# A change to a kernel

A Trainium2 kernel in Tile for eight cores. Each change is traced through the code before it is run; then its result is given, and at the end why.

## The inputs

From the reference program:

~~~python
kernel_name = 'mk_flamingo_gated_d1_seqx_r4_e72141'
~~~

The reference program's inputs, by name, type and shape, before any split over the cores:

~~~text
x: bfloat16 [8, 512, 256]
ctx_512: bfloat16 [8, 1601, 128]
g_xattn: bfloat16 [1]
g_ffn: bfloat16 [1]
L0_xattn_Wk: bfloat16 [256, 256]
L0_xattn_bk: bfloat16 [256]
L0_xattn_Wq: bfloat16 [256, 256]
L0_xattn_bq: bfloat16 [256]
L0_xattn_Wv: bfloat16 [256, 256]
L0_xattn_bv: bfloat16 [256]
L0_xattn_Wck: bfloat16 [128, 256]
L0_xattn_bck: bfloat16 [256]
L0_xattn_Wcq: bfloat16 [256, 256]
L0_xattn_bcq: bfloat16 [256]
L0_xattn_Wcv: bfloat16 [128, 256]
L0_xattn_bcv: bfloat16 [256]
L0_xattn_Wp: bfloat16 [256, 256]
L0_xattn_bp: bfloat16 [256]
L0_ffn_router_W: bfloat16 [2, 256, 6]
L0_ffn_router_b: bfloat16 [2, 6]
L0_ffn_gate_bias: bfloat16 [2, 6]
L0_ffn_exp_Wup: bfloat16 [6, 256, 256]
L0_ffn_exp_bup: bfloat16 [6, 256]
L0_ffn_exp_Wg: bfloat16 [6, 256, 256]
L0_ffn_exp_bg: bfloat16 [6, 256]
L0_ffn_exp_Wdown: bfloat16 [6, 256, 256]
L0_ffn_exp_bdown: bfloat16 [6, 256]
L0_ffn_share_Wup: bfloat16 [256, 512]
L0_ffn_share_bup: bfloat16 [512]
L0_ffn_share_Wg: bfloat16 [256, 256]
L0_ffn_share_bg: bfloat16 [256]
L0_ffn_share_Wdown: bfloat16 [256, 256]
L0_ffn_share_bdown: bfloat16 [256]
L0_ffn_norm_w: bfloat16 [2, 256]
~~~

## The kernel

This version passes the check below.

~~~python
import concourse.bass as bass
from concourse import mybir
BF = mybir.dt.bfloat16
F32 = mybir.dt.float32
I32 = mybir.dt.int32
H16 = mybir.dt.float16
F32R = mybir.dt.float32r
AF = mybir.ActivationFunctionType
OP = mybir.AluOpType
AX = mybir.AxisListType
PSUM = bass.MemoryType.PSUM
T = 512
NK = 1601
NKT = 13
SAFE2 = (60.0 / 0.25) ** 2
H = 16
E = 6
def input_shard_spec():
    b = ("core_a", "core_b", "hbm")
    return {"x": (b, None, None), "ctx_512": (b, None, None)}
def kernel(tc, ins, outs):
    nc = tc.nc
    out = outs[0]
    ctxs = []
    def pool(**kw):
        c = tc.tile_pool(**kw)
        p = c.__enter__()
        ctxs.append(c)
        return p
    cst = pool(name="cst", bufs=1)
    wrk = pool(name="wrk", bufs=2)
    pp = pool(name="pp", bufs=5)
    ps_s = pool(name="ps_s", bufs=2, space=PSUM)
    ps_a = pool(name="ps_a", bufs=1, space=PSUM)
    ps_m = pool(name="ps_m", bufs=2, space=PSUM)
    def mm_tile(shape, dt=F32):
        return ps_m.tile(shape, dt, name="mm", tag="mm")
    ident = cst.tile([128, 128], BF, name="ident")
    nc.gpsimd.memset(ident[:], 0.0)
    nc.gpsimd.affine_select(out=ident[:], in_=ident[:], compare_op=OP.not_equal, fill=1.0, base=0,
                            pattern=[[-1, 128]], channel_multiplier=1)
    rows1 = cst.tile([8, 128], BF, name="rows1")
    ctx_sb = cst.tile([128, NKT, 128], BF, name="ctx_sb")
    nc.vector.memset(ctx_sb[:, 12, :], 0.0)
    identh = cst.tile([128, 128], H16, name="identh")
    nc.gpsimd.memset(identh[:], 0.0)
    nc.gpsimd.affine_select(out=identh[:], in_=identh[:], compare_op=OP.not_equal, fill=1.0, base=0,
                            pattern=[[-1, 128]], channel_multiplier=1)
    ones_r = cst.tile([1, 128], H16, name="ones_r")
    nc.vector.memset(ones_r[:], 1.0)
    zrow = cst.tile([1, 512], BF, name="zrow")
    nc.vector.memset(zrow[:], 0.0)
    blk = cst.tile([128, 8], F32, name="blk")
    nc.vector.tensor_reduce(blk[:], ident[:].rearrange("p (a b) -> p a b", b=16), op=OP.add, axis=AX.X)
    blkw = cst.tile([128, 216], BF, name="blkw")
    nc.gpsimd.memset(blkw[:], 0.0)
    ones32 = cst.tile([32, 128], BF, name="ones32")
    nc.vector.memset(ones32[:], 1.0)
    ysB = cst.tile([128, 2, 256], H16, name="ysB")
    x_sb = cst.tile([128, 4, 256], BF, name="x_sb")
    xv = ins["x"][0, :, :].rearrange("(t p) c -> p t c", p=128)
    nc.sync.dma_start(out=x_sb[:, 0:2, :], in_=xv[:, 0:2, :])
    cv = ins["ctx_512"][0, :, :]
    def load_w(name, rows=256, cols=256, eng=None):
        t = cst.tile([128, rows // 128, cols], BF, name="w_" + name)
        (eng or nc.sync).dma_start(out=t[:], in_=ins[name][:, :].rearrange("(c p) n -> p c n", p=128))
        return t
    cvt = cv[0:1536, :].rearrange("(t p) c -> p t c", p=128)
    nc.sync.dma_start(out=ctx_sb[:, 0:4, :], in_=cvt[:, 0:4, :])
    wck = load_w("L0_xattn_Wck", rows=128, eng=nc.scalar)
    wcq = load_w("L0_xattn_Wcq", eng=nc.scalar)
    for i, n in enumerate(("bq", "bcq", "bk", "bck")):
        nc.scalar.dma_start(out=rows1[2 * i:2 * i + 2, :], in_=ins["L0_xattn_" + n][:].rearrange("(g p) -> g p", g=2))
    wcv = load_w("L0_xattn_Wcv", rows=128)
    for t in range(4, 12, 4):
        nc.sync.dma_start(out=ctx_sb[:, t:t + 4, :], in_=cvt[:, t:t + 4, :])
    nc.sync.dma_start(out=ctx_sb[0:65, 12, :], in_=cv[1536:1601, :])
    wq = load_w("L0_xattn_Wq")
    wk = load_w("L0_xattn_Wk")
    wv = load_w("L0_xattn_Wv")
    nc.sync.dma_start(out=x_sb[:, 2:4, :], in_=xv[:, 2:4, :])
    wp = load_w("L0_xattn_Wp")
    rows2 = cst.tile([34, 128], BF, name="rows2")
    ld = nc.sync.dma_start
    ld(out=rows2[0:12, :], in_=ins["L0_ffn_exp_bup"][:, :].rearrange("e (c p) -> (e c) p", p=128))
    ld(out=rows2[12:24, :], in_=ins["L0_ffn_exp_bg"][:, :].rearrange("e (c p) -> (e c) p", p=128))
    ld(out=rows2[24:28, :], in_=ins["L0_ffn_share_bup"][:].rearrange("(c p) -> c p", p=128))
    ld(out=rows2[28:30, :], in_=ins["L0_ffn_share_bg"][:].rearrange("(c p) -> c p", p=128))
    ld(out=rows2[30:32, :], in_=ins["L0_xattn_bv"][:].rearrange("(c p) -> c p", p=128))
    ld(out=rows2[32:34, :], in_=ins["L0_xattn_bcv"][:].rearrange("(c p) -> c p", p=128))
    bprow = cst.tile([1, 256], BF, name="bprow")
    ld(out=bprow[:], in_=ins["L0_xattn_bp"][:].unsqueeze(0))
    bdn = cst.tile([8, 256], BF, name="bdn")
    ld(out=bdn[0:6, :], in_=ins["L0_ffn_exp_bdown"][:, :])
    ld(out=bdn[6:7, :], in_=ins["L0_ffn_share_bdown"][:].unsqueeze(0))
    ld(out=bdn[7:8, :], in_=ins["L0_ffn_share_bdown"][:].unsqueeze(0))
    gts = cst.tile([128, 2], BF, name="gts")
    ld(out=gts[:, 0:1], in_=ins["g_xattn"][:].partition_broadcast(128))
    ld(out=gts[:, 1:2], in_=ins["g_ffn"][:].partition_broadcast(128))
    rbb = cst.tile([128, 2, 2, 6], BF, name="rbb")
    ld(out=rbb[:, :, 0, :], in_=ins["L0_ffn_router_b"][:, :].partition_broadcast(128))
    ld(out=rbb[:, :, 1, :], in_=ins["L0_ffn_gate_bias"][:, :].partition_broadcast(128))
    nwb = cst.tile([128, 2, 256], BF, name="nwb")
    ld(out=nwb[:], in_=ins["L0_ffn_norm_w"][:, :].partition_broadcast(128))
    rw = cst.tile([128, 2, 2, 6], BF, name="rw")
    ld(out=rw[:], in_=ins["L0_ffn_router_W"][:, :, :].rearrange("j (c p) e -> p j c e", p=128))
    pt = mm_tile([128, 16], BF)
    nc.tensor.transpose(pt[:, 0:8], rows1[:], ident[0:8, 0:8])
    bqk = cst.tile([128, 8], F32, name="bqk")
    nc.vector.tensor_copy(bqk[:], pt[:, 0:8])
    def rsqrt(dst, src, n, tag):
        hb = wrk.tile([128, n], F32, name="rs_h", tag="rs_h" + tag)
        nc.vector.tensor_scalar(hb[:], src, -0.5, None, op0=OP.mult)
        i = wrk.tile([128, n], I32, name="rs_i", tag="rs_i" + tag)
        nc.vector.tensor_scalar(i[:], src.bitcast(I32), 1, None, op0=OP.logical_shift_right)
        nc.vector.tensor_scalar(i[:], i[:], -1.0, float(0x5F3759DF), op0=OP.mult, op1=OP.add)
        y = i[:].bitcast(F32)
        for it in range(2):
            t = wrk.tile([128, n], F32, name="rs_t", tag="rs_t" + tag)
            nc.vector.tensor_tensor(t[:], y, y, op=OP.mult)
            nc.vector.tensor_tensor(t[:], t[:], hb[:], op=OP.mult)
            o = dst if it == 1 else wrk.tile([128, n], F32, name="rs_y", tag="rs_y" + tag)[:]
            nc.vector.scalar_tensor_tensor(o, t[:], 1.5, y, op0=OP.add, op1=OP.mult)
            y = o
    def layernorm(dsts, srcs, tag):
        n = len(srcs)
        mv = wrk.tile([128, n, 2], F32, name="ln_mv", tag="ln_mv" + tag)
        for i in range(n):
            st = wrk.tile([128, 6], F32, name="ln_st", tag="ln_st")
            nc.vector.bn_stats(st[:], srcs[i])
            nc.vector.bn_aggr(mv[:, i, :], st[:])
        ve = wrk.tile([128, n], F32, name="ln_ve", tag="ln_ve" + tag)
        nc.vector.tensor_scalar(ve[:], mv[:, :, 1], 1e-5, None, op0=OP.add)
        r = wrk.tile([128, n], F32, name="ln_r", tag="ln_r" + tag)
        rsqrt(r[:], ve[:], n, tag)
        for i in range(n):
            nc.vector.tensor_scalar(dsts[i], srcs[i], mv[:, i, 0:1], r[:, i:i + 1], op0=OP.subtract, op1=OP.mult)
    xn = cst.tile([128, 4, 256], H16, name="xn")
    xnT = cst.tile([128, 2, T], H16, name="xnT")
    def ln_half(ch, eng):
        ts = range(2 * ch, 2 * ch + 2)
        layernorm([xn[:, t, :] for t in ts], [x_sb[:, t, :] for t in ts], "a")
        ptx = mm_tile([128, 2, 256], H16)
        for c in range(2):
            for u, t in enumerate(ts):
                nc.tensor.transpose(ptx[:, c, 128 * u:128 * u + 128], xn[:, t, 128 * c:128 * c + 128], identh[:])
        eng(xnT[:, :, 256 * ch:256 * ch + 256], ptx[:])
    ctxT = cst.tile([128, NKT * 128], BF, name="ctxT")
    def ctx_t(q, eng):
        n = 4 if q < 3 else 1
        ptx = mm_tile([128, 512], BF)
        for t in range(n):
            nc.tensor.transpose(ptx[:, 128 * t:128 * t + 128], ctx_sb[:, 4 * q + t, :], ident[:])
        eng(ctxT[:, 512 * q:512 * q + 128 * n], ptx[:, 0:128 * n])
    ctx_t(0, nc.scalar.copy)
    ln_half(0, nc.vector.tensor_copy)
    identf = cst.tile([128, 128], F32, name="identf")
    nc.gpsimd.tensor_copy(identf[:], identh[:])
    nc.gpsimd.tensor_copy(blkw[:, 104:112], blk[:])
    nc.gpsimd.memset(ysB[:], 0.0)
    def vec_bias(dst, src, col):
        nc.vector.tensor_scalar(dst, src, bqk[:, col:col + 1], None, op0=OP.add)
    def act_bias(dst, src, col):
        nc.scalar.activation(dst, src, AF.Identity, bias=bqk[:, col:col + 1])
    qz = {k: [cst.tile([128, 2, 8, 256], H16, name=f"qz{k}{G}") for G in range(2)] for k in "sc"}
    kT = {"s": [cst.tile([128, T], H16, name=f"kT{G}") for G in range(2)],
          "c": [cst.tile([128, NKT * 128], H16, name=f"ckT{G}") for G in range(2)]}
    for G in range(2):
        nc.gpsimd.memset(kT["c"][G][:, NK:], 0.0)
    vS = cst.tile([128, 4, H, 17], H16, name="vS")
    vC = cst.tile([128, NKT, H, 17], H16, name="vC")
    nc.gpsimd.memset(vS[:, :, :, 16], 1.0)
    nc.gpsimd.memset(vC[:, :, :, 16], 1.0)
    qraw = {k: [cst.tile([128, T], H16, name=f"q{k}{G}") for G in range(2)] for k in "sc"}
    def proj_x(w, G, ch, bi, dst, evac=None):
        p = mm_tile([128, 256])
        for c in range(2):
            nc.tensor.matmul(p[:], w[:, c, 128 * G:128 * G + 128], xnT[:, c, 256 * ch:256 * ch + 256],
                             start=(c == 0), stop=(c == 1))
        (evac or vec_bias)(dst[:, 256 * ch:256 * ch + 256], p[:], bi + G)
    def proj_q(kind, G, ch, evac=None):
        w, bi = (wq, 0) if kind == "s" else (wcq, 2)
        proj_x(w, G, ch, bi, qraw[kind][G], evac)
    def mask_q(kind, G, ch, heads):
        for h in heads:
            nc.vector.tensor_scalar(qz[kind][G][:, ch, h, :], qraw[kind][G][:, 256 * ch:256 * ch + 256],
                                    blk[:, h:h + 1], None, op0=OP.mult)
    def proj_k(G, ch, evac=None):
        proj_x(wk, G, ch, 4, kT["s"][G], evac)
    def proj_ck(G, q, evac=None):
        n = 512 if q < 3 else NK - 1536
        p = mm_tile([128, 512])
        nc.tensor.matmul(p[:, 0:n], wck[:, 0, 128 * G:128 * G + 128], ctxT[:, 512 * q:512 * q + n], start=True, stop=True)
        (evac or vec_bias)(kT["c"][G][:, 512 * q:512 * q + n], p[:, 0:n], 6 + G)
    def proj_vs(ch):
        t = 2 * ch
        p = mm_tile([128, 2, 256])
        for u in range(2):
            for c in range(2):
                nc.tensor.matmul(p[:, u, :], xnT[:, c, 128 * (t + u):128 * (t + u) + 128], wv[:, c, :],
                                 start=(c == 0), stop=(c == 1))
        nc.vector.tensor_copy(vS[:, t:t + 2, :, 0:16], p[:].rearrange("p t (h d) -> p t h d", d=16))
    def proj_vc(t):
        m = min(2, NKT - t)
        p = mm_tile([128, 2, 256])
        for u in range(m):
            nc.tensor.matmul(p[:, u, :], ctxT[:, 128 * (t + u):128 * (t + u) + 128], wcv[:, 0, :], start=True, stop=True)
        nc.vector.tensor_copy(vC[:, t:t + m, :, 0:16], p[:, 0:m, :].rearrange("p t (h d) -> p t h d", d=16))
    def need_scores(kind, kt):
        if kind == "c" and kt % 4 == 0:
            if kt == 0:
                proj_q("c", 0, 0, act_bias)
                mask_q("c", 0, 0, range(4))
                proj_ck(0, 0, act_bias)
                ctx_t(1, nc.vector.tensor_copy)
            else:
                if kt < 12:
                    ctx_t(kt // 4 + 1, nc.vector.tensor_copy)
                proj_ck(0, kt // 4)
        elif kind == "s" and kt == 0:
            proj_q("s", 0, 0)
            mask_q("s", 0, 0, range(4))
            proj_k(0, 0)
    def need_pv(kind, kt):
        if kind == "c" and kt % 2 == 0:
            proj_vc(kt)
        elif kind == "s" and kt == 0:
            proj_vs(0)
    flag_i = cst.tile([1, 1], I32, name="flag_i")
    flag_m = cst.tile([128, 1], I32, name="flag_m")
    flag_v = []
    def phase_a_fill():
        yield
        yield
        weight_loads()
        mask_q("c", 0, 0, range(4, 8))
        yield
        proj_q("c", 1, 0)
        mask_q("c", 1, 0, range(4))
        yield
        proj_ck(1, 0)
        yield
        mask_q("c", 1, 0, range(4, 8))
        yield
        for q in range(1, 4):
            proj_ck(1, q)
            yield
        proj_q("s", 1, 0)
        mask_q("s", 1, 0, range(4))
        yield
        proj_k(1, 0)
        mask_q("s", 1, 0, range(4, 8))
        yield
        ln_half(1, nc.vector.tensor_copy)
        yield
        mask_q("s", 0, 0, range(4, 8))
        yield
        for kind in "cs":
            for G in range(2):
                proj_q(kind, G, 1)
                yield
        for G in range(2):
            proj_k(G, 1)
            yield
        proj_vs(1)
        yield
        pieces = [qraw["s"][0][:], qraw["s"][1][:], qraw["c"][0][:], qraw["c"][1][:], kT["s"][0][:], kT["s"][1][:]]
        for q in range(4):
            n = 512 if q < 3 else NK - 1536
            for G in range(2):
                pieces.append(kT["c"][G][:, 512 * q:512 * q + n])
        npc = len(pieces)
        pn = ps_a.tile([8 * npc, 512], F32, name="pn", tag="z")
        sqs = {}
        masks = [(k, G, hs) for k in "cs" for G in range(2) for hs in (range(4), range(4, 8))]
        for i in range(npc + 2):
            if i < npc:
                sq = wrk.tile([128, 512], BF, name="sq", tag="sq", bufs=3)
                n = pieces[i].shape[-1]
                nc.gpsimd.tensor_tensor(sq[:, 0:n], pieces[i], pieces[i], op=OP.mult)
                sqs[i] = (sq, n)
            if i < len(masks):
                mask_q(masks[i][0], masks[i][1], 1, masks[i][2])
            if i >= 2:
                sq, n = sqs.pop(i - 2)
                o = 8 * (i - 2)
                nc.tensor.matmul(pn[:, 0:n], blkw[:, 104 - o:104 - o + 8 * npc], sq[:, 0:n], start=(i == 2),
                                 stop=(i == npc + 1), skip_group_check=True)
            yield
        nm = wrk.tile([8 * npc, 1], F32, name="nm", tag="nm", bufs=1)
        nc.vector.tensor_reduce(nm[:], pn[:], op=OP.max, axis=AX.X)
        p = mm_tile([1, 8 * npc])
        nc.tensor.matmul(p[:], nm[:], identf[0:8 * npc, 0:8 * npc], start=True, stop=True)
        yield
        row = wrk.tile([1, 14, 8], F32, name="nrow", tag="nrow", bufs=1)
        nc.vector.tensor_copy(row[:, 0:npc, :].rearrange("p a b -> p (a b)"), p[:])
        for i in (8, 10, 12):
            nc.vector.tensor_tensor(row[:, 6:8, :], row[:, 6:8, :], row[:, i:i + 2, :], op=OP.max)
        nc.vector.tensor_tensor(row[:, 0:4, :], row[:, 0:4, :], row[:, 4:8, :], op=OP.mult)
        f1 = wrk.tile([1, 2], BF, name="f1", tag="f1", bufs=1)
        f2 = wrk.tile([1, 1], F32, name="f2", tag="f2", bufs=1)
        nc.vector.tensor_reduce(f2[:], row[:, 0:4, :], op=OP.max, axis=AX.XY)
        nc.vector.tensor_scalar(f2[:], f2[:], SAFE2, None, op0=OP.is_le)
        nc.vector.tensor_scalar(f1[:, 0:1], f2[:], -1.0, 1.0, op0=OP.mult, op1=OP.add)
        nc.vector.tensor_copy(flag_i[:], f1[:, 0:1])
        p = mm_tile([128, 1])
        nc.tensor.matmul(p[:], ones32[0:1, :], f1[:, 0:1], start=True, stop=True)
        nc.vector.tensor_copy(flag_m[:], p[:])
        yield
    bff = cst.tile([128, 34], F32, name="bff")
    bfh = cst.tile([128, 34], F32, name="bfh")
    brow = cst.tile([1, 256], H16, name="brow")
    tg = cst.tile([128, 2], F32, name="tg")
    rwf = cst.tile([128, 2, 2, 6], F32, name="rwf")
    def ffn_prep():
        pt = mm_tile([128, 64], BF)
        nc.tensor.transpose(pt[:, 0:34], rows2[:], ident[0:34, 0:34])
        nc.vector.tensor_copy(bff[:], pt[:, 0:34])
        nc.vector.tensor_scalar(bfh[:], bff[:], 0.5, None, op0=OP.mult)
        yield
        bvs = cst.tile([128, 2], H16, name="bvs")
        nc.vector.tensor_tensor(bvs[:], bff[:, 30:32], bff[:, 32:34], op=OP.add)
        pb = mm_tile([1, 256])
        for c in range(2):
            nc.tensor.matmul(pb[:], bvs[:, c:c + 1], wp[:, c, :], start=(c == 0), stop=(c == 1))
        nc.vector.tensor_tensor(brow[:], pb[:], bprow[:], op=OP.add)
        yield
        nc.scalar.activation(tg[:], gts[:], AF.Tanh)
        nc.gpsimd.tensor_copy(rwf[:], rw[:])
        yield
    def tile_r(name, cols=256):
        return cst.tile([128, 2, cols], F32R, name="w_" + name)
    def load_r(t, name):
        nc.gpsimd.tensor_copy(t[0:1, 0, 0:1], kT["c"][0][0:1, 512:513])
        nc.gpsimd.dma_start(out=t[:], in_=ins[name][:, :].rearrange("(c p) n -> p c n", p=128))
    swup = tile_r("swup", 512)
    swg = tile_r("swg")
    swd = tile_r("swd")
    swdh = tile_r("swdh")
    ew = {}
    for n in ("Wup", "Wg", "Wdown"):
        ew[n] = [cst.tile([128, 2, 256], F32R, name=f"e{n}{e}") for e in range(E)]
    sel = cst.tile([8, 8, 128], H16, name="sel")
    def weight_loads():
        load_r(swup, "L0_ffn_share_Wup")
        load_r(swg, "L0_ffn_share_Wg")
        load_r(swd, "L0_ffn_share_Wdown")
        nc.gpsimd.tensor_scalar(swdh[:], swd[:].bitcast(F32), 0.5, None, op0=OP.mult)
        for e in range(E):
            for n in ("Wup", "Wg", "Wdown"):
                t = ew[n][e]
                nc.gpsimd.tensor_copy(t[0:1, 0, 0:1], kT["c"][0][0:1, 512:513])
                nc.gpsimd.dma_start(out=t[:], in_=ins["L0_ffn_exp_" + n][e, :, :].rearrange("(c p) n -> p c n", p=128))
        nc.gpsimd.memset(sel[:], 0.0)
        nc.gpsimd.affine_select(out=sel[:], in_=sel[:], compare_op=OP.not_equal, fill=1.0, base=0,
                                pattern=[[-1, 8], [0, 128]], channel_multiplier=1)
    every = cst.tile([128, 1, 8, 512], BF, name="every")
    def attention(ch, y, mT=None, first=False):
        q0, W, nt = 256 * ch, 256, 2
        blocks = [("c", kt, q0, W) for kt in range(NKT)]
        for kt in range((q0 + W) // 128):
            qs = max(q0, kt * 128)
            blocks.append(("s", kt, qs, q0 + W - qs))
        items = [(g, *b) for g in range(4) for b in blocks]
        scs, accs = {}, {}
        def scores(i):
            g, kind, kt, qs, w = items[i]
            if first and g == 0:
                need_scores(kind, kt)
            G, hb = g // 2, 4 * (g % 2)
            sc = ps_s.tile([128, 4, 256], F32, name="sc", tag="sc")
            kk = kT[kind][G][:, 128 * kt:128 * kt + 128]
            qq = qz[kind][G][:, ch, :, qs - q0:qs - q0 + w]
            if mT is None:
                for j in range(0, 4, 2):
                    nc.tensor.matmul(sc[:, j:j + 2, 0:w], kk, qq[:, hb + j:hb + j + 2, :], start=True, stop=True)
            else:
                for j in range(4):
                    r = 16 * (kind == "c") + 4 * g + j
                    mrow = wrk.tile([32, 256], BF, name="mrow", tag="mrow")
                    nc.vector.tensor_scalar(mrow[:, 0:w], mT[:, qs:qs + w], identf[0:32, r:r + 1], None, op0=OP.mult)
                    nc.tensor.matmul(sc[:, j, 0:w], kk, qq[:, hb + j, :], start=True, stop=False)
                    nc.tensor.matmul(sc[:, j, 0:w], ones32[:], mrow[:, 0:w], start=False, stop=True)
            scs[i] = sc
        def exps(i):
            g, kind, kt, qs, w = items[i]
            sc = scs.pop(i)
            p = pp.tile([128, 4, 256], BF, name="p", tag="p")
            nc.scalar.activation(p[:, :, 0:w], sc[:, :, 0:w], AF.Exp, scale=0.25)
            if kind == "s" and kt * 128 >= q0:
                nc.gpsimd.affine_select(out=p[:, :, 0:128], in_=p[:, :, 0:128],
                                        pattern=[[0, 4], [1, 128]], base=0, channel_multiplier=-1,
                                        compare_op=OP.is_ge, fill=0.0)
            return p
        def pv(i, p):
            g, kind, kt, qs, w = items[i]
            if first and g == 0:
                need_pv(kind, kt)
            if i % len(blocks) == 0:
                acc = ps_a.tile([128, nt, 2, 4, 17], F32, name="acc", tag="acc")
                ncol = nt * 2 * 4 * 17
                nc.tensor.matmul(acc[:].rearrange("p a b c d -> p (a b c d)"), zrow[:, 0:128], zrow[:, 0:ncol],
                                 start=True, stop=False, skip_group_check=True)
                accs[g] = acc
            acc = accs[g]
            rows = 65 if (kind == "c" and kt == 12) else 128
            v = vS if kind == "s" else vC
            for j in range(4):
                for u in range(w // 128):
                    qt = (qs - q0) // 128 + u
                    nc.tensor.matmul(acc[:, qt, 0 if kind == "s" else 1, j, :],
                                     p[0:rows, j, 128 * u:128 * u + 128],
                                     v[0:rows, kt, 4 * g + j, :],
                                     start=False, stop=False, skip_group_check=True)
            if i % len(blocks) == len(blocks) - 1:
                rc = wrk.tile([128, nt * 8], F32, name="rc", tag="rc")
                af = acc[:].rearrange("p a b c d -> p (a b c) d")
                nc.vector.reciprocal(rc[:], af[:, :, 16])
                ym = wrk.tile([128, nt, 2, 64], F32, name="ym", tag="ym")
                nc.vector.tensor_tensor(ym[:].rearrange("p a b (c d) -> p (a b c) d", d=16), af[:, :, 0:16],
                                        rc[:].unsqueeze(2).to_broadcast([128, nt * 8, 16]), op=OP.mult)
                nc.gpsimd.tensor_tensor(y[:, :, 64 * g:64 * g + 64], ym[:, :, 0, :], ym[:, :, 1, :], op=OP.add)
        scores(0)
        scores(1)
        for i in range(len(items)):
            p = exps(i)
            if i + 2 < len(items):
                scores(i + 2)
            pv(i, p)
            yield
    def row_max():
        mT = cst.tile([32, T], BF, name="mT")
        for qt in range(4):
            m = wrk.tile([128, 32], F32, name="mx", tag="mx", bufs=1)
            for h in range(16):
                G = h // 8
                lq = {k: qz[k][G][:, qt // 2, h % 8, 128 * (qt % 2):128 * (qt % 2) + 128] for k in "sc"}
                n = 128 * qt + 128
                sc = ps_s.tile([128, 4, 256], F32, name="sc", tag="sc")
                s1 = sc[:].rearrange("p a b -> p (a b)")
                nc.tensor.matmul(s1[:, 0:n], lq["s"], kT["s"][G][:, 0:n], start=True, stop=True)
                st = wrk.tile([128, 512], F32, name="mst", tag="yz", bufs=1)
                nc.vector.tensor_copy(st[:, 0:n], s1[:, 0:n])
                nc.gpsimd.affine_select(out=st[:, n - 128:n], in_=st[:, n - 128:n], pattern=[[-1, 128]], base=0,
                                        channel_multiplier=1, compare_op=OP.is_ge, fill=-3.0e38)
                nc.vector.tensor_reduce(m[:, h:h + 1], st[:, 0:n], op=OP.max, axis=AX.X)
                mc = wrk.tile([128, 4], F32, name="mxc", tag="mxc")
                for q in range(4):
                    nq = 512 if q < 3 else NK - 1536
                    if q % 2 == 0:
                        sc = ps_s.tile([128, 4, 256], F32, name="sc", tag="sc")
                        s1 = sc[:].rearrange("p a b -> p (a b)")
                    o = 512 * (q % 2)
                    nc.tensor.matmul(s1[:, o:o + nq], lq["c"], kT["c"][G][:, 512 * q:512 * q + nq], start=True, stop=True)
                    nc.vector.tensor_reduce(mc[:, q:q + 1], s1[:, o:o + nq], op=OP.max, axis=AX.X)
                nc.vector.tensor_reduce(m[:, 16 + h:17 + h], mc[:], op=OP.max, axis=AX.X)
            mb = wrk.tile([128, 32], BF, name="mxb", tag="mxb", bufs=1)
            nc.vector.tensor_scalar(mb[:], m[:], -1.0, None, op0=OP.mult)
            pm = mm_tile([32, 128], BF)
            nc.tensor.transpose(pm[:], mb[:], ident[:])
            nc.vector.tensor_copy(mT[:, 128 * qt:128 * qt + 128], pm[:])
        return mT
    def attn_post(q0, y, res):
        W, nt = 256, 2
        yT = wrk.tile([128, 2, W], H16, name="yT", tag="yT")
        pty = mm_tile([128, 2, W], H16)
        for u in range(nt):
            for c in range(2):
                nc.tensor.transpose(pty[:, c, 128 * u:128 * u + 128], y[:, u, 128 * c:128 * c + 128], identh[:])
        nc.vector.tensor_copy(yT[:], pty[:])
        x1 = wrk.tile([128, nt, 256], F32, name="x1", tag="x1")
        for u in range(nt):
            po = mm_tile([128, 256])
            for c in range(2):
                nc.tensor.matmul(po[:], yT[:, c, 128 * u:128 * u + 128], wp[:, c, :], start=(c == 0), stop=False)
            nc.tensor.matmul(po[:], ones_r[:], brow[:], start=False, stop=True)
            nc.vector.scalar_tensor_tensor(x1[:, u, :], po[:], tg[:, 0:1], x_sb[:, q0 // 128 + u, :],
                                           op0=OP.mult, op1=OP.add)
        xf = wrk.tile([128, nt, 256], F32, name="xf", tag="xf")
        layernorm([xf[:, u, :] for u in range(nt)], [x1[:, u, :] for u in range(nt)], "b")
        res.append((x1, xf))
    def to_T(xf, W):
        nt = W // 128
        xfT = wrk.tile([128, 2, W], F32, name="xfT", tag="xfT", bufs=1)
        xfR = wrk.tile([128, 2, W], F32R, name="xfR", tag="xfR", bufs=1)
        ptx = mm_tile([128, 2, W])
        for u in range(nt):
            for c in range(2):
                nc.tensor.transpose(ptx[:, c, 128 * u:128 * u + 128], xf[:, u, 128 * c:128 * c + 128], identf[:])
        nc.vector.tensor_copy(xfR[:], ptx[:])
        nc.scalar.copy(xfT[:], ptx[:])
        return xfT, xfR
    def ffn(x1, xf, q0, W, ob, tail):
        nt = W // 128
        for j in range(2):
            xfT, xfR = to_T(xf, W)
            pg = mm_tile([128, nt, 8])
            for u in range(nt):
                for c in range(2):
                    nc.tensor.matmul(pg[:, u, 0:6], xfT[:, c, 128 * u:128 * u + 128], rwf[:, j, c, :],
                                     start=(c == 0), stop=(c == 1))
            yield
            gb = wrk.tile([128, nt, 2, 8], F32, name="gb", tag="gb")
            nc.vector.memset(gb[:, :, :, 6:8], -1e30)
            nc.vector.tensor_tensor(gb[:, :, 0, 0:6], pg[:, :, 0:6],
                                    rbb[:, j, 0, :].unsqueeze(1).to_broadcast([128, nt, 6]), op=OP.add)
            nc.vector.tensor_tensor(gb[:, :, 1, 0:6], gb[:, :, 0, 0:6],
                                    rbb[:, j, 1, :].unsqueeze(1).to_broadcast([128, nt, 6]), op=OP.add)
            m8 = wrk.tile([128, nt, 8], F32, name="m8", tag="m8")
            selw = wrk.tile([128, nt, 6], F32, name="selw", tag="selw")
            gm = wrk.tile([128, nt, 6], F32, name="gm", tag="gm")
            sm = wrk.tile([128, nt], F32, name="sm", tag="sm")
            wb = wrk.tile([128, nt, 8], H16, name="wb", tag="wb")
            for u in range(nt):
                nc.vector.max(m8[:, u, :], gb[:, u, 1, :])
                nc.vector.tensor_scalar(selw[:, u, :], gb[:, u, 1, 0:6], m8[:, u, 1:2], 0.5, op0=OP.is_ge, op1=OP.mult)
            nc.vector.tensor_tensor(gm[:], selw[:], gb[:, :, 0, 0:6], op=OP.mult)
            nc.vector.tensor_reduce(sm[:], gm[:], op=OP.add, axis=AX.X)
            nc.vector.tensor_tensor(gm[:], gb[:, :, 0, 0:6], sm[:].unsqueeze(2).to_broadcast([128, nt, 6]), op=OP.subtract)
            nc.scalar.activation(gm[:], gm[:], AF.Tanh)
            nc.vector.scalar_tensor_tensor(wb[:, :, 0:6], gm[:], 1.0, selw[:], op0=OP.add, op1=OP.mult)
            nc.vector.memset(wb[:, :, 6:8], 1.0)
            ptw = mm_tile([8, W], H16)
            for u in range(nt):
                nc.tensor.transpose(ptw[:, 128 * u:128 * u + 128], wb[:, u, :], identh[:])
            wT = wrk.tile([8, W], H16, name="wT", tag="wT")
            nc.vector.tensor_copy(wT[:], ptw[:])
            yield
            wB = wrk.tile([128, E, W], F32, name="wB", tag="wB", bufs=1)
            for e in range(0, E, 2):
                pw = mm_tile([128, 2, W])
                for u in range(2):
                    nc.tensor.matmul(pw[:, u, :], sel[:, e + u, :], wT[:], start=True, stop=True)
                if tail:
                    nc.scalar.copy(wB[:, e:e + 2, :], pw[:])
                else:
                    nc.vector.tensor_scalar(wB[:, e:e + 2, :], pw[:], 0.5, None, op0=OP.mult)
            yield
            z = ps_a.tile([128, nt, 256], F32, name="z", tag="z")
            nc.tensor.matmul(z[:].rearrange("p a b -> p (a b)"), zrow[:, 0:128], zrow[:, 0:nt * 256],
                             start=True, stop=False, skip_group_check=True)
            for u in range(nt):
                nc.tensor.matmul(z[:, u, :], wT[:, 128 * u:128 * u + 128], bdn[:], start=False, stop=False,
                                 skip_group_check=True)
            def wsel(e):
                if e < E:
                    return (lambda hc, ic: ew["Wup"][e][:, hc, 128 * ic:128 * ic + 128],
                            lambda ic, jc: ew["Wg"][e][:, ic, 128 * jc:128 * jc + 128],
                            lambda ic: ew["Wdown"][e][:, ic, :], 2 * e, 12 + 2 * e)
                q = e - E
                return (lambda hc, ic: swup[:, hc, 256 * q + 128 * ic:256 * q + 128 * ic + 128],
                        lambda ic, jc: swg[:, ic, 128 * jc:128 * jc + 128],
                        lambda ic: (swd if tail else swdh)[:, ic, :], 24 + 2 * q, 28)
            def stage_up(e):
                up, gw, dn, bu, bg = wsel(e)
                if tail:
                    sct = ps_s.tile([128, 4, 256], F32, name="sc", tag="sc")
                    ph = sct[:, 0:2, :]
                    pgt = sct[:, 2:4, :]
                else:
                    ph = mm_tile([128, 2, W])[:]
                    pgt = None
                for ic in range(2):
                    for hc in range(2):
                        nc.tensor.matmul(ph[:, ic, :], up(hc, ic), xfR[:, hc, :], start=(hc == 0), stop=(hc == 1))
                hb = wrk.tile([128, 2, W], F32R, name="hb", tag="hb", bufs=3)
                for ic in range(2):
                    nc.vector.tensor_scalar(hb[:, ic, :], ph[:, ic, :], bff[:, bu + ic:bu + ic + 1], None, op0=OP.add)
                hw = None
                if tail and e < E:
                    hw = wrk.tile([128, 2, W], F32, name="gh", tag="gh", bufs=2)
                    nc.gpsimd.tensor_tensor(hw[:], hb[:].bitcast(F32), wB[:, e, :].unsqueeze(1).to_broadcast([128, 2, W]),
                                            op=OP.mult)
                return hb, pgt, hw
            def stage_gate(e, hb, pgt, hw):
                up, gw, dn, bu, bg = wsel(e)
                if pgt is None:
                    pgt = mm_tile([128, 2, W])[:]
                for jc in range(2):
                    for ic in range(2):
                        nc.tensor.matmul(pgt[:, jc, :], gw(ic, jc), hb[:, ic, :], start=(ic == 0), stop=(ic == 1))
                sg = wrk.tile([128, 2, W], F32, name="sg", tag="sg", bufs=2)
                av = wrk.tile([128, 2, W], F32R, name="av", tag="av", bufs=3)
                wbe = wB[:, e, :].unsqueeze(1).to_broadcast([128, 2, W]) if e < E else None
                if tail:
                    for jc in range(2):
                        nc.scalar.activation(sg[:, jc, :], pgt[:, jc, :], AF.Silu, bias=bff[:, bg + jc:bg + jc + 1])
                    nc.vector.tensor_tensor(av[:], sg[:], hw[:] if e < E else hb[:].bitcast(F32), op=OP.mult)
                else:
                    gh = wrk.tile([128, 2, W], F32, name="gh", tag="gh", bufs=2)
                    for jc in range(2):
                        nc.scalar.activation(sg[:, jc, :], pgt[:, jc, :], AF.Tanh, bias=bfh[:, bg + jc:bg + jc + 1], scale=0.5)
                        nc.vector.scalar_tensor_tensor(gh[:, jc, :], pgt[:, jc, :], bff[:, bg + jc:bg + jc + 1],
                                                       hb[:, jc, :].bitcast(F32), op0=OP.add, op1=OP.mult)
                    if e < E:
                        nc.gpsimd.tensor_tensor(gh[:], gh[:], wbe, op=OP.mult)
                    nc.vector.scalar_tensor_tensor(av[:], sg[:], 1.0, gh[:], op0=OP.add, op1=OP.mult)
                return av
            def stage_down(e, av):
                up, gw, dn, bu, bg = wsel(e)
                for u in range(nt):
                    for ic in range(2):
                        nc.tensor.matmul(z[:, u, :], av[:, ic, 128 * u:128 * u + 128], dn(ic), start=False,
                                         stop=False, skip_group_check=True)
            order = [6, 7, 0, 1, 2, 3, 4, 5]
            hbs, avs = {}, {}
            for i in range(len(order) + 2):
                if i < 8:
                    hbs[i] = stage_up(order[i])
                    yield
                if 1 <= i < 9:
                    avs[i - 1] = stage_gate(order[i - 1], *hbs.pop(i - 1))
                    yield
                if i >= 2:
                    stage_down(order[i - 2], avs.pop(i - 2))
                    yield
            yz = wrk.tile([128, nt, 256], F32, name="yz", tag="yz", bufs=1)
            nc.vector.tensor_tensor(yz[:], z[:], xf[:], op=OP.add)
            mv = wrk.tile([128, nt, 2], F32, name="rm_mv", tag="rm_mv")
            for u in range(nt):
                st = wrk.tile([128, 6], F32, name="rm_st", tag="rm_st")
                nc.vector.bn_stats(st[:], yz[:, u, :])
                nc.vector.bn_aggr(mv[:, u, :], st[:])
            ms = wrk.tile([128, nt], F32, name="ms", tag="ms")
            nc.vector.tensor_tensor(ms[:], mv[:, :, 0], mv[:, :, 0], op=OP.mult)
            nc.vector.scalar_tensor_tensor(ms[:], ms[:], 1e-6, mv[:, :, 1], op0=OP.add, op1=OP.add)
            r = wrk.tile([128, nt], F32, name="rm_r", tag="rm_r")
            rsqrt(r[:], ms[:], nt, "c")
            xf = wrk.tile([128, nt, 256], F32, name="xf2", tag=f"xf2{j}", bufs=1)
            for u in range(nt):
                nc.vector.scalar_tensor_tensor(xf[:, u, :], yz[:, u, :], r[:, u:u + 1], nwb[:, j, :],
                                               op0=OP.mult, op1=OP.mult)
        for u in range(nt):
            nc.vector.scalar_tensor_tensor(ob[:, 256 * u:256 * u + 256], xf[:, u, :], tg[:, 1:2], x1[:, u, :],
                                           op0=OP.mult, op1=OP.add)
    def gather(ob, slot, q0, W):
        nt = W // 128
        ev = every[:, slot, :, 0:nt * 256]
        with tc.collective(replica_groups=[list(range(8))], shared_outs=[ev], sems=1) as cc:
            (recv,) = cc.sems
            cc.remote_dma_broadcast_einops(ev, ob[:], remote_sem=recv, repeat="R p f -> S p R f")
            cc.wait_inc(recv, 16, acquire=[ev])
        for b in range(8):
            nc.sync.dma_start(out=out[b, q0:q0 + W, :].rearrange("(u p) c -> p u c", p=128),
                              in_=ev[:, b, :].rearrange("p (u c) -> p u c", c=256))
    def weave(main, fill, ratio):
        credit = 0.0
        alive = True
        for _ in main:
            credit += ratio
            while alive and credit >= 1.0:
                credit -= 1.0
                try:
                    next(fill)
                except StopIteration:
                    alive = False
        if alive:
            for _ in fill:
                pass
    def chain(*gs):
        for g in gs:
            yield from g
    r = []
    y0 = cst.tile([128, 2, 256], H16, name="y0")
    y1 = cst.tile([128, 2, 256], H16, name="y1")
    weave(attention(0, y0, first=True), chain(phase_a_fill(), ffn_prep()), 0.75)
    fl = nc.values_load(flag_i[0:1, 0:1], min_val=0, max_val=1)
    tc.mark_branch_hint_location("safe")
    with tc.If(fl > 0, label="safe", preferred_fallthrough_block=False):
        mT = row_max()
        for _ in attention(0, y0, mT):
            pass
        for _ in attention(1, ysB, mT):
            pass
    attn_post(0, y0, r)
    obs = [cst.tile([128, 512], BF, name=f"ob{i}") for i in range(2)]
    weave(attention(1, y1), ffn(r[0][0], r[0][1], 0, 256, obs[0], False), 0.85)
    gather(obs[0], 0, 0, 256)
    nc.vector.copy_predicated(y1[:], flag_m[:].unsqueeze(2).to_broadcast([128, 2, 256]), ysB[:])
    attn_post(256, y1, r)
    for _ in ffn(r[1][0], r[1][1], 256, 256, obs[1], True):
        pass
    gather(obs[1], 0, 256, 256)
    for c in reversed(ctxs):
        c.__exit__(None, None, None)
~~~

## The check

Each version is built for the chip and then run in the instruction-level simulator with its race detector on. The run must end, and the outputs must be finite and agree with the reference within bounds. A version can fail by a data race, a semaphore race, a deadlock, NaN or inf, wrong values, a read of memory that it has not written, or a refusal by the build. The simulator fills memory that was never written with NaN and refuses most reads of bytes that still belong to an earlier tile. Tile gives a tile its slot at its first write; tiles of one tag take their slots in the order in which the code first writes them, while other ready work may be reordered; a deadlock over slots is found when the kernel is built.

## Change 1, to the kernel above

~~~diff
--- before.py
+++ after.py
@@ -230,9 +230,6 @@
     flag_m = cst.tile([128, 1], I32, name="flag_m")
     flag_v = []
     def phase_a_fill():
-        yield
-        yield
-        weight_loads()
         mask_q("c", 0, 0, range(4, 8))
         yield
         proj_q("c", 1, 0)
@@ -307,6 +304,8 @@
         nc.tensor.matmul(p[:], ones32[0:1, :], f1[:, 0:1], start=True, stop=True)
         nc.vector.tensor_copy(flag_m[:], p[:])
         yield
+        flag_v.append(nc.values_load(flag_i[0:1, 0:1], min_val=0, max_val=1))
+        yield
     bff = cst.tile([128, 34], F32, name="bff")
     bfh = cst.tile([128, 34], F32, name="bfh")
     brow = cst.tile([1, 256], H16, name="brow")
@@ -330,9 +329,10 @@
         yield
     def tile_r(name, cols=256):
         return cst.tile([128, 2, cols], F32R, name="w_" + name)
-    def load_r(t, name):
-        nc.gpsimd.tensor_copy(t[0:1, 0, 0:1], kT["c"][0][0:1, 512:513])
-        nc.gpsimd.dma_start(out=t[:], in_=ins[name][:, :].rearrange("(c p) n -> p c n", p=128))
+    def load_r(t, name, e=None):
+        src = ins[name][:, :] if e is None else ins[name][e, :, :]
+        nc.gpsimd.tensor_copy(t[0:1, 0, 0:1], kT["c"][0][0:1, 0:1])
+        nc.gpsimd.dma_start(out=t[:], in_=src.rearrange("(c p) n -> p c n", p=128))
     swup = tile_r("swup", 512)
     swg = tile_r("swg")
     swd = tile_r("swd")
@@ -343,17 +343,21 @@
     sel = cst.tile([8, 8, 128], H16, name="sel")
     def weight_loads():
         load_r(swup, "L0_ffn_share_Wup")
+        yield
         load_r(swg, "L0_ffn_share_Wg")
+        yield
         load_r(swd, "L0_ffn_share_Wdown")
-        nc.gpsimd.tensor_scalar(swdh[:], swd[:].bitcast(F32), 0.5, None, op0=OP.mult)
+        yield
         for e in range(E):
             for n in ("Wup", "Wg", "Wdown"):
-                t = ew[n][e]
-                nc.gpsimd.tensor_copy(t[0:1, 0, 0:1], kT["c"][0][0:1, 512:513])
-                nc.gpsimd.dma_start(out=t[:], in_=ins["L0_ffn_exp_" + n][e, :, :].rearrange("(c p) n -> p c n", p=128))
-        nc.gpsimd.memset(sel[:], 0.0)
-        nc.gpsimd.affine_select(out=sel[:], in_=sel[:], compare_op=OP.not_equal, fill=1.0, base=0,
-                                pattern=[[-1, 8], [0, 128]], channel_multiplier=1)
+                load_r(ew[n][e], "L0_ffn_exp_" + n, e)
+                yield
+            if e == 0:
+                nc.gpsimd.tensor_scalar(swdh[:], swd[:].bitcast(F32), 0.5, None, op0=OP.mult)
+                nc.gpsimd.memset(sel[:], 0.0)
+                nc.gpsimd.affine_select(out=sel[:], in_=sel[:], compare_op=OP.not_equal, fill=1.0, base=0,
+                                        pattern=[[-1, 8], [0, 128]], channel_multiplier=1)
+                yield
     every = cst.tile([128, 1, 8, 512], BF, name="every")
     def attention(ch, y, mT=None, first=False):
         q0, W, nt = 256 * ch, 256, 2
@@ -643,28 +647,37 @@
         for b in range(8):
             nc.sync.dma_start(out=out[b, q0:q0 + W, :].rearrange("(u p) c -> p u c", p=128),
                               in_=ev[:, b, :].rearrange("p (u c) -> p u c", c=256))
-    def weave(main, fill, ratio):
-        credit = 0.0
-        alive = True
+    def weave(main, *fills):
+        fills = [[g, ratio, -ratio * start] for g, ratio, start in fills]
         for _ in main:
-            credit += ratio
-            while alive and credit >= 1.0:
-                credit -= 1.0
-                try:
-                    next(fill)
-                except StopIteration:
-                    alive = False
-        if alive:
-            for _ in fill:
-                pass
+            for f in fills:
+                if f[0] is None:
+                    continue
+                f[2] += f[1]
+                while f[2] >= 1.0 and f[0] is not None:
+                    f[2] -= 1.0
+                    try:
+                        next(f[0])
+                    except StopIteration:
+                        f[0] = None
+        for f in fills:
+            if f[0] is not None:
+                for _ in f[0]:
+                    pass
     def chain(*gs):
         for g in gs:
             yield from g
     r = []
     y0 = cst.tile([128, 2, 256], H16, name="y0")
     y1 = cst.tile([128, 2, 256], H16, name="y1")
-    weave(attention(0, y0, first=True), chain(phase_a_fill(), ffn_prep()), 0.75)
-    fl = nc.values_load(flag_i[0:1, 0:1], min_val=0, max_val=1)
+    def post_ffn():
+        attn_post(0, y0, r)
+        yield
+        yield from ffn(r[0][0], r[0][1], 0, 256, obs[0], False)
+    PE, POOL = mybir.EngineType.PE, mybir.EngineType.Pool
+    with tc.manual_schedule(engines={PE, POOL}):
+        weave(attention(0, y0, first=True), (ffn_prep(), 0.2, 8), (phase_a_fill(), 1.0, 0), (weight_loads(), 0.5, 3))
+    fl = flag_v[0]
     tc.mark_branch_hint_location("safe")
     with tc.If(fl > 0, label="safe", preferred_fallthrough_block=False):
         mT = row_max()
@@ -672,9 +685,9 @@
             pass
         for _ in attention(1, ysB, mT):
             pass
-    attn_post(0, y0, r)
     obs = [cst.tile([128, 512], BF, name=f"ob{i}") for i in range(2)]
-    weave(attention(1, y1), ffn(r[0][0], r[0][1], 0, 256, obs[0], False), 0.85)
+    with tc.manual_schedule(engines={PE}):
+        weave(attention(1, y1), (post_ffn(), 0.85, 0))
     gather(obs[0], 0, 0, 256)
     nc.vector.copy_predicated(y1[:], flag_m[:].unsqueeze(2).to_broadcast([128, 2, 256]), ysB[:])
     attn_post(256, y1, r)
~~~

### Trace

1. Hunks in the diff's order.
 - `phase_a_fill` head: two bare `yield`s and `weight_loads()` are removed.
 - `phase_a_fill` tail: `flag_v.append(nc.values_load(flag_i...))` and a `yield` are added.
 - `load_r`: takes `e`; its gate read moves from `kT["c"][0]` column 512 to column 0.
 - `weight_loads`: becomes a generator; `swdh` and `sel` are written after the `e == 0` loads.
 - `weave`: takes several fills, each (generator, ratio, start).
 - Driver: `post_ffn`, `manual_schedule` for PE and Pool, new ratios, `fl = flag_v[0]`; `attn_post(0, ...)` moves inside the second weave.
 - No tile shape or pool size changes.

2. Pacing of the new `weave`. Each fill starts with credit `-ratio * start` and gains `ratio` at each yield of `main`.
 - `(phase_a_fill(), 1.0, 0)`: credit 0, then 1.0 after trip i=0, so call n of this generator runs right after trip i = n-1.
 - `(weight_loads(), 0.5, 3)`: credit starts at -1.5 and reaches 1.0 at the fifth yield, after i=4. It has 3 + 18 + 1 = 22 yielding steps, the last near yield 47.
 - `(ffn_prep(), 0.2, 8)`: credit starts at -1.6; its first call comes at about yield 13 or 14.
 - `attention(0)` yields 4 groups x (13 + 2) = 60 times, so all three finish inside it.

3. Does `load_r` gate on written bytes? `kT["c"][0][0:1, 0:1]` is written by `proj_ck(0, 0, act_bias)` in `need_scores("c", 0)`, which `scores(0)` issues before the main loop. The first `load_r` is traced after i=4. This closes at `scores(0)`. The copy writes an F32R tile from H16 on GpSimd in SBUF, with the same operand types as before; only the column moves.

4. Is `swdh` still made from loaded data? `nc.gpsimd.tensor_scalar(swdh[:], swd[:].bitcast(F32), ...)` comes after `load_r(swd, ...)` in the code, so its dependency on the DMA is recorded. Pool in code order merely blocks until that load lands, and the load waits on nothing behind it in Pool. `sel` and `swdh` are first read in `ffn`, in the second weave. Closed.

5. Order of `phase_a_fill` against `need_scores`. The removal of two empty yields and the ratio of 1.0 instead of 0.75 make the fill run earlier, so each call must be checked against its producer. Calls of the new generator:
 - call 1: `mask_q("c", 0, 0, range(4, 8))`
 - call 2: `proj_q("c", 1, 0)` and a mask
 - call 3: `proj_ck(1, 0)`
 - call 4: `mask_q("c", 1, 0, range(4, 8))`
 - calls 5, 6, 7: `proj_ck(1, 1)`, `(1, 2)`, `(1, 3)`
 - call 8: `proj_q("s", 1, 0)` and a mask
 - call 9: `proj_k(1, 0)` and a mask
 - call 10: `ln_half(1, ...)`
 - call 11: `mask_q("s", 0, 0, range(4, 8))`
 - calls 12 to 15: the four `proj_q(kind, G, 1)`.

6. Call 1 reads `qraw["c"][0][:, 0:256]`, written by `proj_q("c", 0, 0, act_bias)` in `scores(0)`. Closed. Are calls 5 to 7 ahead of `ctxT`? In trip i the code issues `scores(i + 2)`.
 - `ctx_t(1)` is issued in `scores(0)`; call 5 is fine.
 - `ctx_t(2)` is issued at kt=4, in trip i=2; call 6, after i=5, is fine.
 - `ctx_t(3)` is issued at kt=8, in trip i=6; call 7 follows that same trip. It is just in time, because the yield comes after `scores(i + 2)` and `pv`.

7. Call 11 is the first fill step that reads a self-attention tile of group G=0. `mask_q` reads
 `qraw[kind][G][:, 256 * ch:256 * ch + 256]`, here `qraw["s"][0][:, 0:256]`. Who writes it? Only `proj_q("s", 0, 0)` writes these columns, and it sits in
 `elif kind == "s" and kt == 0:` of `need_scores`.
 In group 0 the blocks are 13 context blocks (items 0 to 12), then ("s", 0) as item 13 and ("s", 1) as item 14. `scores(13)` is issued by `if i + 2 < len(items): scores(i + 2)` at i=11.
 Call 11 runs after i=10, when the last issued scores are `scores(12)`, a context block. The reads of `qraw["s"][0]` are therefore traced one full trip before its write.

8. Can another write cover those bytes first? `proj_q("s", 1, 0)` at call 8 writes `qraw["s"][1]`, a different tile. `proj_q("s", 0, 1)` at call 14 writes columns 256:512, and later than call 11. No memset touches `qraw`. The tile comes from `cst` under its own name `qs0` with one buffer, so no older content stands there under that name. At call 11 the tile has had no write at all, and hence no slot yet.

9. Could scheduling rescue it? Dependencies are recorded in code order: the four `tensor_scalar` reads precede the `proj_q` evacuation, which becomes a write after a read. No reordering of VectorE work may put that write first. The version before the change had two more empty calls and ratio 0.75, so this mask was call 13, reached at the eighteenth main yield (i=17), well after i=11. The `qz["s"][0]` heads 4 to 7 are read from group 1 onward, so any NaN so produced would also go into real scores.

10. Other masks and projections in the fill:
 - Call 8 writes `qraw["s"][1]` from `xnT` half 0, filled by `ln_half(0)`. Fine.
 - Calls 12 to 15 follow `ln_half(1)`. Fine.
 - The norm pieces need all of `kT["c"][0]`; its last part comes at `scores(12)` in trip i=10. The first piece is call 19, after i=18. Fine.
 - `kT["s"][0]` half 0 is written at trip 11, before call 19. Fine.

11. Does the flag exist for `fl = flag_v[0]`? There are 14 + 2 calls for the pieces, 19 to 34, then calls 35, 36 and 37. Call 37 appends the value after `nc.vector.tensor_copy(flag_i[:], ...)` of call 36, within 60 trips. Closed.

12. Slots under PE code order. Each `mm` tile is filled and evacuated within its own step, and `sc` has two buffers with `exps(i)` traced before `scores(i + 2)`. `pn` and the later `z` share tag `z`; `pn` is last read by `nm` before `ffn` begins. No cycle appears in the printed lines.

13. Second weave: `post_ffn` calls `attn_post(0, y0, r)` on its first call, before `r[0]` is read, and `obs` is bound before that weave. `gather(obs[0], ...)` follows the whole weave. Closed.

14. Weighing. The one fault is in step 7: `mask_q("s", 0, 0, range(4, 8))` reads `qraw["s"][0]` a trip before its only producer, on every schedule, since the counts use an exact credit of 1.0. It should be met as a read of memory never written. The nearest rival is the same fault reported as the NaN fill reaching the scores. The forecast is a read of unwritten bytes.

Verdict before the run: it reads memory that it has not written, or goes out of bounds (chance of passing: 3 in 100).

### Result

The version read memory that it had not written, or went out of bounds.

~~~text
concourse.bass_interp.WorkerFailure: Worker process crashed during simulation: 1 (exit code 1), 2 (exit code 1), 3 (exit code 1), 4 (exit code 1), 5 (exit code 1), 6 (exit code 1), 7 (exit code 1), 8 (exit code 1)
Worker 1 raised RuntimeError: Attempt to read data for sbuf tensor qs0_247 (id: 56) accessed memory that's uninitialized
(The other workers' errors are in this exception's `raised`, and on stderr.)
~~~

## Trying a fix

Step 7 found this fault: `qs0_247` in the message is the tile named `qs0`, that is `qraw["s"][0]`, read at call 11 ahead of `proj_q("s", 0, 0)`. The mask must follow trip i=11; moving it behind the four projections keeps the fill's start and every later call.

~~~diff
--- before.py
+++ after.py
@@ -251,10 +251,10 @@
         ln_half(1, nc.vector.tensor_copy)
         yield
-        mask_q("s", 0, 0, range(4, 8))
-        yield
         for kind in "cs":
             for G in range(2):
                 proj_q(kind, G, 1)
                 yield
+        mask_q("s", 0, 0, range(4, 8))
+        yield
         for G in range(2):
             proj_k(G, 1)
~~~

The mask becomes call 15, after i=14, while its producer is traced at i=11; its first reader, `scores(28)`, is traced at i=26. The four projections move one call earlier but still follow `ln_half(1)` at call 10, and calls from 16 on keep their places. No tile is added. The remaining risk is a fault hidden so far: code order on PE and Pool, or `values_load` inside the manual schedule. Passing is likely. Chance of passing: 82 in 100.

The patched version passed the check.

The run confirms that tracing this mask as call 15 removes the uninitialized read, and no second fault appeared; the patched version was not run on a chip. It cures the fault by placing the consumer behind its producer and undoes no line of the change. It gives up only the mask's early place, now four calls later. The passing run covers PE and Pool order together, and proves neither hunk alone.

## Why change 1 failed

Tile takes dependencies from the order in which the code traces accesses. A read traced before its tile's first write gets no dependency on that write; the later evacuation waits for the read instead. The kernel's own pacing, two empty calls and ratio 0.75, was the only protection.

A chip would be harmed (not run): heads 4 to 7 of `qz["s"][0]` for the first query half would be masked copies of old SBUF bytes, and the code never redoes that mask.

The trace in hindsight. Step 7 decided it, and its count holds. Steps 8 and 9 close the other writers and the hope of reordering.

Step 12 is false in "Each `mm` tile is filled and evacuated within its own step": the `p` that takes `nm` is filled in call 35 and copied to `row` in call 36, and `pg` in `ffn` is filled before a `yield` and read after it. No other `mm` tile is first written in either gap, so nothing follows from it.

The patched version settles the doubts over the flag, the PE order and the second weave as far as the check goes.

To carry over. When a change drops, adds or moves steps of an interleaved generator or alters its pace, recount at which trip each of its reads is traced and compare that with the trip that traces the producer in the other generator.
